# A change to a kernel

A Trainium2 kernel in raw Bass. Each change is traced through the code before it is run; then its result is given, and at the end why.

## The inputs

From the reference program:

~~~python
kernel_name = 'mk_gnn_resnorm_d4_gnn_r32_6cab62'
~~~

The reference program's inputs, by name, type and shape:

~~~text
x: float32 [3125, 16]
src: int32 [103125]
dst: int32 [103125]
edge_attr_16: float32 [103125, 16]
edge_type_8: int32 [103125]
edge_type_90: int32 [103125]
edge_weight: float32 [103125]
L0_gnn_weight: float32 [16]
L0_gnn_self_loop_weight: float32 []
L1_gnn_W_l: float32 [16, 16]
L1_gnn_b_l: float32 [16]
L1_gnn_W_r: float32 [16, 16]
L2_gnn_edge_emb: float32 [8, 256]
L2_gnn_w_ih: float32 [48, 16]
L2_gnn_w_hh: float32 [48, 16]
L2_gnn_b_ih: float32 [48]
L2_gnn_b_hh: float32 [48]
L3_gnn_Ws: float32 [16, 16]
L3_gnn_Wa: float32 [1, 48]
L3_gnn_weight: float32 [30, 16, 16]
L3_gnn_w_comp: float32 [90, 30]
~~~

## The kernel

This version passes the check below. Parts that the changes do not touch are left out, as marked.

~~~python
import concourse.bass as bass
from concourse import mybir
from contextlib import ExitStack
NODES, EDGES, D = 3125, 103125, 16
P = 128
HI = -(-NODES // P)
GROUPS = 5
BLOCKS = HI // GROUPS
SPAN = BLOCKS * P
PADDED = HI * P
TILES = -(-EDGES // P)
T = 13
FULL = EDGES // (P * T) * T
TAIL = EDGES - FULL * P
BATCHES = TILES // T
TURNS = BATCHES // 2
TYPES, RELS, BASES = 8, 90, 30
PARTS = 3
ROW3 = D + 1
CUT = 30
COLS = [PARTS * D + 1, PARTS * D, PARTS * D, PARTS * 2 * D]
STRIDE = [256, 256, 256, 512]
BANKS = [3, 3, 3, 5]
STAGES = 8
EPS = 1e-5
BY_DMA = [5, 5, 9, 9]
PICKS = [T - n for n in BY_DMA]
PICKED = max(PICKS)
TYPED = PICKS[2]
HALF = 4
CODES = [1, 1, 2, 2]
GD = GROUPS * D
STEP2 = -(-NODES * 2 * P * T // EDGES)
STEP1 = STEP2 // 2
MARGIN = (P - STEP1) // 2
SPREAD = MARGIN + PADDED + 1
class Steps:
    def __init__(self, sem):
        self.sem, self.base, self.at, self.turn = sem, 0, 0, None
    def mark(self, ins):
        ins.then_inc(self.sem, 1)
        self.at += 1
    def value(self):
        return self.base + self.at + (0 if self.turn is None else self.turn)
def gnn_kernel(nc, a, tables, out):
    fp32, bf16, fp16, i32 = mybir.dt.float32, mybir.dt.bfloat16, mybir.dt.float16, mybir.dt.int32
    ALU, ACT, AX = mybir.AluOpType, mybir.ActivationFunctionType, mybir.AxisListType
    assert BATCHES * T == TILES and TURNS * 2 == BATCHES and BLOCKS * GROUPS == HI
    with ExitStack() as ctx:
        def sb(name, shape, dt=fp32):
            return ctx.enter_context(nc.sbuf_tensor(name, shape, dt))
        def sem(name):
            return ctx.enter_context(nc.semaphore(name))
        rows = [sb(f"row_number{k}", [P, TILES]) for k in range(3)]
        code = sb("code", [P, TILES])
        in_group = sb("in_group", [P, TILES, GROUPS], bf16)
# ... lines 57 to 59 left out
        row_ring = sb("row_ring", [P, 2, T], i32)
        code_ring = sb("code_ring", [P, 2, T])
        gathered_rows = sb("gathered_rows", [P, 2, T, ROW3])
        onehot = sb("onehot", [P, 2, T, BLOCKS * P], bf16)
        moving = sb("moving", [P, 2, T * GROUPS * COLS[3]], bf16)
# ... lines 65 to 73 left out
        lookup = room[:, 0:2 * GROUPS * PICKED * P].rearrange("p (q j e) -> p q j e", q=2, j=GROUPS)
        near_onehot = room[:, 2 * GROUPS * PICKED * P:(2 * GROUPS * PICKED + 2 * T) * P].rearrange("p (q t c) -> p q t c", q=2, t=T)
        code_all = moving[:, :, 0:PICKED * P].bitcast(fp16)
        masked = moving[:, 0, PICKED * P:PICKED * P + 2 * PICKED * GD].bitcast(fp32)
        at = PICKED * P + 2 * PICKED * GD
        product = moving[:, 0, at:at + 2 * TYPED * D * D].bitcast(fp32)
        type_all = moving[:, 1, PICKED * P:(PICKED + 2 * TYPED) * P].bitcast(fp16).rearrange("p (q e) -> p q e", q=2)
        at = (PICKED + 2 * TYPED) * P
        type_lookup = moving[:, 1, at:at + 2 * TYPED * P].rearrange("p (q e) -> p q e", q=2)
        gates = moving[:, 0, 0:2 * HI * 4 * D].bitcast(fp32).rearrange("p (h c) -> p h c", h=HI)
        type_f = [moving[:].rearrange("p q c -> p (q c)")[:, 2 * k * TILES:2 * (k + 1) * TILES].bitcast(fp32) for k in range(2)]
        source_x = sb("source_x", [P, TYPED, D])
        source_tmp = sb("source_tmp", [P, TYPED, D])
        type_raw = [sb("emb_rows", [TYPES, D * D]), sb("wrel_by_rel", [RELS, D * D])]
        type_rest = sb("type_rest", [RELS, D * D])
        type_parts = [sb("emb_parts", [TYPES, PARTS, D * D], bf16), sb("wrel_parts", [RELS, PARTS, D * D], bf16)]
        spread = sb("spread", [P, SPREAD])
        xparts = sb("xparts", [P, BLOCKS, PARTS, GD], bf16)
        fold = sb("fold", [2 * PARTS * D, 2 * D])
        fold1 = sb("fold1", [COLS[0], D + 1])
        block_code = sb("block_code", [P, GROUPS])
        bounds = sb("bounds", [P, 2])
        ones = sb("ones", [P, 1])
        far = sb("far", [1, 1], i32)
        parts = sb("parts", [P, 2, T * COLS[3]], bf16)
# ... lines 99 to 114 left out
        count = sb("count", [P, BLOCKS * P], fp16)
# ... lines 116 to 135 left out
        sums = ctx.enter_context(nc.psum_tensor("sums", [P, 5 * 512], fp32))
        nodes = ctx.enter_context(nc.psum_tensor("nodes", [P, 3, 512], fp32))
# ... lines 138 to 145 left out
        ring_ready = sem("ring_ready")
        gathered = [[sem(f"gathered{k}_{q}") for q in range(2)] for k in range(4)]
        taken = sem("taken")
        moving_ready = sem("moving_ready")
        added = sem("added")
# ... lines 151 to 174 left out
        far_ready = sem("far_ready")
# ... lines 176 to 178 left out
        code_all_ready = [sem(f"code_all_ready{q}") for q in range(2)]
        types_ready = sem("types_ready")
        type_parts_ready = sem("type_parts_ready")
        by_rel_loaded = sem("by_rel_loaded")
        lookup_ready = sem("lookup_ready")
        picked = sem("picked")
        mask_done = sem("mask_done")
        picked_taken = sem("picked_taken")
        window_taken = sem("window_taken")
# ... lines 188 to 190 left out
        def sums_of(layer):
            return sums[:, 0:BLOCKS * STRIDE[layer]].rearrange("p (j c) -> p j c", j=BLOCKS)
        def by_group(t):
            return t.rearrange("p (a j) d -> p j a d", j=BLOCKS)
        def part_of(layer, lo):
            c = COLS[layer]
            return sums_of(layer)[:, :, 0:GROUPS * c].rearrange("p j (a c) -> p j a c", a=GROUPS)[:, :, :, lo:lo + D]
        x = cat[:, :, 0:D]
        XPOSE = -(-HI // 4)
        GATES = -(-HI // 8)
# ... lines 201 to 203 left out
        order += [f"l2_xpose{g}" for g in range(XPOSE)] + [f"l2_gates{g}" for g in range(GATES)]
        order += [f"t3_xpose{g}" for g in range(XPOSE)] + [f"t3_rows{h}_{c}" for h in range(HI) for c in range(3)]
        fill_no = {n: k for k, n in enumerate(order)}
        def picked_at(layer, q, t):
            banks = PICKS[layer] // HALF
            return 512 * (banks * q + t // HALF) + GD * (t % HALF)
        def picked_rows(layer, q):
            banks = PICKS[layer] // HALF
            return (sums[:, 512 * banks * q:512 * banks * (q + 1)].rearrange("p (k c) -> p k c", k=banks)[:, :, 0:HALF * GD]
                    .rearrange("p k (r d) -> p k r d", d=D))
        def matrices(q):
            return sums[:, 1024:2048] if q == 0 else nodes[:, 1:3, :].rearrange("p k c -> p (k c)")
        def window_sums(q, c):
            return sums[0:c, 2048:2048 + P] if q == 0 else nodes[0:c, 0, 0:P]
        def folded(h, d):
            at = 512 * (h // T) + d * (h % T) if d == 2 * D else d * h
            return sums[:, at:at + d]
        def bank(name):
            return nodes[:, fill_no[name] % 3, :]
        def four(g):
            return range(4 * g, min(4 * g + 4, HI))
# ... lines 225 to 227 left out
            def load_edges(tile, name, s, width=1):
                sp.dma_start(tile[:, 0:FULL * width], a[name]).then_inc(s, 16)
                whole = TAIL // T
                sp.dma_start(tile[0:whole, FULL * width:TILES * width],
                             a[name + "_tail"][0:whole * T * width].rearrange("(p t) -> p t", p=whole)).then_inc(s, 16)
                sp.dma_start(tile[whole:whole + 1, FULL * width:(FULL + TAIL - whole * T) * width],
                             a[name + "_tail"][whole * T * width:TAIL * width].rearrange("(p t) -> p t", p=1)).then_inc(s, 16)
# ... lines 235 to 274 left out
                def send(b, q):
                    at = b * (T * P) + BY_DMA[layer] * P
                    sp.dma_start(code_all[:, q, 0:n], tables["codes"][bass.ds(at, n)].partition_broadcast(P)).then_inc(code_all_ready[q], 16)
                    if CODES[layer] == 2:
                        at = at + (layer - 1) * TILES * P
                        sp.dma_start(type_all[:, q, 0:n], tables["codes"][bass.ds(at, n)].partition_broadcast(P)).then_inc(code_all_ready[q], 16)
# ... lines 281 to 310 left out
        def _(pool):
            nc.gpsimd.iota(count_i[:], pattern=[[1, BLOCKS * P]], base=0, channel_multiplier=0).then_inc(iota_done, 1)
            nc.gpsimd.iota(diff[:], pattern=[[1, P]], base=0, channel_multiplier=-1,
                           allow_small_or_imprecise_dtypes=True).then_inc(iota_done, 1)
            nc.gpsimd.iota(starts, pattern=[[STEP2, TURNS], [STEP1, 2], [0, T]], base=-MARGIN,
                           channel_multiplier=0).then_inc(starts_done, 1)
            pool.wait_ge(far_ready, 1)
            is_far = pool.alloc_register("is_far_pool")
            pool.reg_load(is_far, far[0:1, 0:1])
            def gather(layer, tiles):
                table = (a["x"], tables["rows1"], tables["rows2"], tables["rows3"])[layer]
                width = ROW3 if layer == 3 else D
                with pool.Fori(0, TURNS) as i:
                    for q in range(2):
                        pool.wait_ge(ring_ready, i * 2 + (layer * BATCHES + q + 1))
                        pool.sem_inc(pool_turn, 1)
                        for t in range(tiles):
                            nc.gpsimd.indirect_dma_start(
                                gathered_rows[:, q, t, 0:width], None, table,
                                bass.IndirectOffsetOnAxis(row_ring[:, q, t:t + 1], 0)).then_inc(gathered[layer][q], 16)
            for layer in range(4):
                if layer == 1:
                    pool.wait_ge(table1_saved, 16)
                if layer == 2:
                    pool.wait_ge(table2_saved, 16)
                if layer == 3:
                    for s in range(STAGES):
                        pool.wait_ge(table3_saved[s], 16 * len(range(s, HI, STAGES)))
                with pool.If_eq(is_far, 0):
                    gather(layer, BY_DMA[layer])
                with pool.Else():
                    gather(layer, T)
        @block.scalar
        def _(act):
            def evacuate(name, dst, src, done, value):
                act.wait_ge(filled, fill_no[name] + 1)
                nc.scalar.copy(dst, src).then_inc(done, 1)
                act.wait_ge(done, value)
                act.sem_inc(emptied[fill_no[name] % 3], 1)
            def transpose_out(step, rows, base):
                for g in range(XPOSE):
                    n = 128 * len(four(g))
                    evacuate(f"{step}_xpose{g}", catT[0:rows, 512 * g:512 * g + n],
                             bank(f"{step}_xpose{g}")[0:rows, 0:n], catT_ready, base + g + 1)
            def feed(layer):
                numbers = rows[max(0, layer - 1)]
                with act.Fori(0, TURNS) as i:
                    for q in range(2):
                        act.wait_ge(taken, i * 2 + (layer * BATCHES + q + 1))
                        nc.scalar.copy(row_ring[:, q, :], numbers[:, bass.ds(i * (2 * T) + q * T, T)]).then_inc(act_step, 1)
                        nc.scalar.copy(code_ring[:, q, :], code[:, bass.ds(i * (2 * T) + q * T, T)]).then_inc(act_step, 1)
                        act.wait_ge(act_step, i * 4 + (layer * 2 * BATCHES + 2 * q + 2))
                        act.sem_inc(ring_ready, 1)
            def root(k):
                act.wait_ge(var_ready, k)
                nc.scalar.activation(var[:], var[:], ACT.Sqrt, bias=eps[:], scale=1.0 / D).then_inc(std_ready, 1)
            evacuate("wrel", wrel_rows[:], bank("wrel")[0:RELS, 0:D * D], wrel_out, 1)
            def codes_out(k):
                last, n = TILES % P, -(-TILES // P) - 5
                evacuate(f"codes{k}_0", codesT[:, k, 0:4, :].rearrange("t c p -> t (c p)"), bank(f"codes{k}_0"), codesT_part, 2 * k + 1)
                b = bank(f"codes{k}_1")
                act.wait_ge(filled, fill_no[f"codes{k}_1"] + 1)
                nc.scalar.copy(codesT[:, k, 4:4 + n, :].rearrange("t c p -> t (c p)"), b[:, 0:n * P])
                nc.scalar.copy(codesT[0:last, k, 4 + n, :], b[0:last, n * P:(n + 1) * P]).then_inc(codesT_part, 1)
                act.wait_ge(codesT_part, 2 * k + 2)
                act.sem_inc(emptied[fill_no[f"codes{k}_1"] % 3], 1)
            for k in range(3):
                codes_out(k)
            act.wait_ge(edges_ready[0], 1)
            feed(0)
            root(1)
            act.wait_ge(edges_ready[1], 1)
            feed(1)
            transpose_out("l1", 2 * D, 0)
# ... lines 385 to 410 left out
        def _(dve):
            step = Steps(dve_step)
            def link(ins):
                step.mark(ins)
                dve.wait_ge(step.sem, step.value())
            V = nc.vector
# ... lines 417 to 449 left out
            def split_by_span(f, group, rest):
                link(V.tensor_scalar(group, f, float(SPAN), None, ALU.is_ge))
                for k in range(2, GROUPS):
                    link(V.scalar_tensor_tensor(group, f, float(SPAN * k), group, ALU.is_ge, ALU.add))
                link(V.scalar_tensor_tensor(rest, group, -float(SPAN), f, ALU.mult, ALU.add))
# ... lines 455 to 459 left out
            def empty(name, ins_of):
                dve.wait_ge(filled, fill_no[name] + 1)
                link(ins_of(bank(name)))
                dve.sem_inc(emptied[fill_no[name] % 3], 1)
# ... lines 464 to 507 left out
            dve.wait_ge(x_loaded, 32)
            dve.sem_inc(taken, 2)
            dve.sem_inc(picked_taken, 2)
            dve.sem_inc(window_taken, 2)
            def tiles_of(b, lo=0, hi=T):
                return bass.ds(b * T + lo, hi - lo)
            def cut_message(layer, b, q, wait_rows, step, between, done):
                gap = [0]
                def link(ins):
                    step.mark(ins)
                    value = step.value()
                    between(gap[0])
                    gap[0] += 1
                    dve.wait_ge(step.sem, value)
                c, d = COLS[layer], 2 * D if layer == 3 else D
                par = parts[:, q, 0:T * c].rearrange("p (t c) -> p t c", t=T)
                msg = got = gathered_rows[:, q, :, 0:D]
                if layer == 0:
                    step.mark(V.memset(par[:, :, c - 1], 1.0))
                if layer == 2:
                    link(V.tensor_tensor(attr_tmp[:], attr[:, tiles_of(b), :],
                                         score_wide[:, 1, :].unsqueeze(1).to_broadcast([P, T, D]), ALU.mult))
                    step.mark(V.tensor_reduce(attr_score[:, tiles_of(b)], attr_tmp[:], AX.X, ALU.add))
                wait_rows()
                if layer == 0:
                    msg = message[:, :, 0:D]
                    link(V.tensor_tensor(msg, got, edge_w[:, tiles_of(b)].unsqueeze(2).to_broadcast([P, T, D]), ALU.mult))
                if layer == 3:
                    msg = message[:]
                    step.mark(V.tensor_tensor(score[:], gathered_rows[:, q, :, D], attr_score[:, tiles_of(b)], ALU.add))
                    link(V.tensor_copy(message[:, :, 0:D], got))
                    link(V.tensor_tensor(message[:, :, D:2 * D], got, score[:].unsqueeze(2).to_broadcast([P, T, D]), ALU.mult))
                link(V.tensor_copy(par[:, :, 0:d], msg))
                link(V.tensor_tensor(rest[:, :, 0:d], msg, par[:, :, 0:d], ALU.subtract))
                dve.sem_inc(taken, 1)
                link(V.tensor_copy(par[:, :, d:2 * d], rest[:, :, 0:d]))
                last = V.tensor_tensor(par[:, :, 2 * d:3 * d], rest[:, :, 0:d], par[:, :, d:2 * d], ALU.subtract)
                if done:
                    last.then_inc(done, 1)
                else:
                    link(last)
                return par
            def loop_of(step, turns, body):
                step.base, step.at = step.base + step.at, 0
                probe = marks_of[body.layer_kind]
                with dve.Fori(0, turns) as i:
                    step.turn = i * probe
                    body(i)
                assert step.at == probe, (body.layer_kind, step.at)
                step.base, step.at, step.turn = step.base + turns * probe, 0, None
            def far_scatter(layer):
                c = COLS[layer]
                def turn(i):
                    for q in range(2):
                        b = i * 2 + q
                        now = b + (layer * BATCHES + 1)
                        dve.wait_ge(ring_ready, now)
                        dve.wait_ge(added, now)
                        for t in range(T):
                            V.tensor_scalar(onehot[:, q, t, :], count[:], code_ring[:, q, t:t + 1], None, ALU.is_equal)
                        par = cut_message(layer, b, q,
                                          lambda: dve.wait_ge(gathered[layer][q], i * (16 * T) + 16 * T), away,
                                          lambda n: None, None)
                        V.tensor_tensor(moving[:, q, 0:T * GROUPS * c].rearrange("p (t a c) -> p t a c", t=T, a=GROUPS),
                                        par.unsqueeze(2).to_broadcast([P, T, GROUPS, c]),
                                        in_group[:, tiles_of(b), :].unsqueeze(3).to_broadcast([P, T, GROUPS, c]),
                                        ALU.mult).then_inc(moving_ready, 1)
                turn.layer_kind = ("far", layer)
                loop_of(away, TURNS, turn)
                dve.wait_ge(sums_ready, layer + 1)
                step_ = away
                d = 2 * D if layer == 3 else D
                def link(ins):
                    step_.mark(ins)
                    dve.wait_ge(step_.sem, step_.value())
# ... lines 583 to 590 left out
            def near_scatter(layer):
                c, by_dma, n = COLS[layer], BY_DMA[layer], PICKS[layer]
                per_load = 16 * CODES[layer]
                loads = sum(16 * k * TURNS for k in CODES[:layer])
                banks = n // HALF
                types = (TYPES, RELS)[layer - 2]
                def link(ins):
                    near.mark(ins)
                    dve.wait_ge(near.sem, near.value())
                def look_up(b, q, turn):
                    dve.wait_ge(code_all_ready[q], turn * per_load + (loads + per_load))
                    if CODES[layer] == 2:
                        V.tensor_scalar(type_lookup[0:types, q, 0:n * P], type_all[0:types, q, 0:n * P],
                                        block_code[0:types, 0:1], None, ALU.is_equal)
                    for j in range(BLOCKS):
                        last = V.tensor_scalar(lookup[:, q, j, 0:n * P], code_all[:, q, 0:n * P], block_code[:, j:j + 1], None, ALU.is_equal)
                    last.then_inc(lookup_ready, 1)
                def windows(b, q, lo=0, hi=T):
                    if lo == 0:
                        dve.wait_ge(ring_ready, b + (layer * BATCHES + 1))
                    for t in range(lo, hi):
                        V.tensor_scalar(near_onehot[:, q, t, :], count[:, 0:P], code_ring[:, q, t:t + 1], None, ALU.is_equal)
                def send(b, q, turn, following):
                    steps = {0: 6, 1: 5, 2: 8, 3: 9}[layer]
                    def some(k):
                        if following:
                            windows(b + 1, 1 - q, k * T // steps, (k + 1) * T // steps)
                    dve.wait_ge(picked, b + (layer * BATCHES + 1))
                    group = in_group[:, tiles_of(b, by_dma), :].rearrange("p t a -> p (t a)")
                    mask = masked[:, 0:n * GD]
                    V.tensor_tensor(mask.rearrange("p (k r d) -> p k r d", k=banks, d=D), picked_rows(layer, q),
                                    group.rearrange("p (k r) -> p k r", k=banks).unsqueeze(3)
                                    .to_broadcast([P, banks, HALF * GROUPS, D]), ALU.mult).then_inc(mask_done, 1)
                    some(0)
                    dve.wait_ge(mask_done, b + (layer * BATCHES + 1))
                    row = gathered_rows[:, q, by_dma:T, 0:D] if layer < 2 else source_x[:]
                    near.mark(V.tensor_reduce(row, mask.rearrange("p (t a d) -> p t d a", t=n, a=GROUPS), AX.X, ALU.add))
                    value = near.value()
                    some(1)
                    dve.wait_ge(near.sem, value)
                    ahead = 2
                    if layer >= 2:
                        near.mark(V.tensor_tensor(product.rearrange("p (t o i) -> p t o i", t=n, o=D),
                                                  matrices(q).rearrange("p (t o i) -> p t o i", t=n, o=D),
                                                  source_x[:].unsqueeze(2).to_broadcast([P, n, D, D]), ALU.mult))
                        value = near.value()
                        if layer == 3:
                            near.mark(V.tensor_tensor(source_tmp[:], source_x[:],
                                                      score_wide[:, 0, :].unsqueeze(1).to_broadcast([P, n, D]), ALU.mult))
                            value = near.value()
                        some(2)
                        dve.wait_ge(near.sem, value)
                        dve.sem_inc(picked_taken, 1)
                        if layer == 3:
                            near.mark(V.tensor_reduce(gathered_rows[:, q, by_dma:T, D], source_tmp[:], AX.X, ALU.add))
                        near.mark(V.tensor_reduce(gathered_rows[:, q, by_dma:T, 0:D].rearrange("p t o -> p t o"),
                                                  product.rearrange("p (t o i) -> p t o i", t=n, o=D), AX.X, ALU.add))
                        value = near.value()
                        some(3)
                        dve.wait_ge(near.sem, value)
                        ahead = 4
                    else:
                        dve.sem_inc(picked_taken, 1)
                    cut_message(layer, b, q, lambda: dve.wait_ge(gathered[layer][q], turn * (16 * by_dma) + 16 * by_dma), near,
                                lambda k: some(ahead + k), moving_ready)
                def add_window(b, q, turn):
                    dve.wait_ge(added, b + (layer * BATCHES + 3))
                    at = bass.ds(turn * STEP2 + q * STEP1, P)
                    V.tensor_tensor(spread[0:c, at], spread[0:c, at], window_sums(q, c), ALU.add).then_inc(window_taken, 1)
                part = [xparts[:, :, k, :].rearrange("p j (a d) -> p j a d", a=GROUPS) for k in range(PARTS)]
                link(V.tensor_copy(part[0], by_group(x)))
                link(V.tensor_tensor(by_group(square[:]), by_group(x), part[0], ALU.subtract))
                link(V.tensor_copy(part[1], by_group(square[:])))
                link(V.tensor_tensor(part[2], by_group(square[:]), part[1], ALU.subtract))
                look_up(0, 0, 0)
                windows(0, 0)
                look_up(1, 1, 0)
                send(0, 0, 0, True)
                def turn(i):
                    look_up(i * 2 + 2, 0, i + 1)
                    add_window(i * 2, 0, i)
                    send(i * 2 + 1, 1, i, True)
                    look_up(i * 2 + 3, 1, i + 1)
                    add_window(i * 2 + 1, 1, i)
                    send(i * 2 + 2, 0, i + 1, True)
                turn.layer_kind = ("near", layer)
                loop_of(near, TURNS - 1, turn)
                add_window(BATCHES - 2, 0, TURNS - 1)
                send(BATCHES - 1, 1, TURNS - 1, False)
                add_window(BATCHES - 1, 1, TURNS - 1)
                dve.wait_ge(window_taken, (layer + 1) * BATCHES + 2)
                dve.sem_inc(spread_ready, 1)
                dve.wait_ge(sums_ready, layer + 1)
# ... lines 684 to 692 left out
                    if layer == 0:
                        link(V.tensor_copy(inv_count[:], b[:, :, D]))
                dve.sem_inc(sums_taken, 1)
            marks_of = {("far", 0): 12, ("far", 1): 8, ("far", 2): 12, ("far", 3): 14,
                        ("near", 0): 12, ("near", 1): 8, ("near", 2): 16, ("near", 3): 22}
            def scatter(layer):
                with dve.If_eq(is_far, 0):
                    near_scatter(layer)
                with dve.Else():
                    far_scatter(layer)
            def wide(t, n=D):
                return t.unsqueeze(1).to_broadcast([P, HI, n])
            def each(t):
                return t.unsqueeze(2).to_broadcast([P, HI, D])
            def norm(layer, ready):
                link(V.tensor_reduce(mean[:], y[:], AX.X, ALU.add))
                link(V.tensor_scalar(mean[:], mean[:], 1.0 / D, None, ALU.mult))
                link(V.tensor_tensor(y[:], y[:], each(mean[:]), ALU.subtract))
                link(V.tensor_tensor(square[:], y[:], y[:], ALU.mult))
                V.tensor_reduce(var[:], square[:], AX.X, ALU.add).then_inc(var_ready, 1)
                dve.wait_ge(std_ready, layer + 1)
                link(V.reciprocal(mean[:], var[:]))
                link(V.tensor_tensor(x, y[:], each(mean[:]), ALU.mult))
                dve.sem_inc(cat_ready, 1)
# ... lines 717 to 779 left out
        def _(pe):
            def start(name):
                n = fill_no[name]
                if n >= 3:
                    pe.wait_ge(emptied[n % 3], n // 3)
                return bank(name)
            def transpose(step, rows):
                for g in range(XPOSE):
                    b = start(f"{step}_xpose{g}")
                    for k, h in enumerate(four(g)):
                        last = nc.tensor.transpose(b[0:rows, k * P:(k + 1) * P], cat[:, h, 0:rows], ident[:])
                    last.then_inc(filled, 1)
# ... lines 792 to 807 left out
            def near_scatter(layer):
                c, n = COLS[layer], PICKS[layer]
                def pick(b, q):
                    pe.wait_ge(lookup_ready, b + (layer * BATCHES + 1))
                    pe.wait_ge(picked_taken, b + (layer * BATCHES + 1))
                    for t in range(n if layer >= 2 else 0):
                        for k in range(PARTS):
                            types = (TYPES, RELS)[layer - 2]
                            nc.tensor.matmul(matrices(q)[:, t * D * D:(t + 1) * D * D], type_lookup[0:types, q, t * P:(t + 1) * P],
                                             type_parts[layer - 2][:, k, :], start=k == 0, stop=k == PARTS - 1)
                    for t in range(n):
                        at = picked_at(layer, q, t)
                        for j in range(BLOCKS):
                            for k in range(PARTS):
                                last = nc.tensor.matmul(sums[:, at:at + GD], lookup[:, q, j, t * P:(t + 1) * P], xparts[:, j, k, :],
                                                        start=j == 0 and k == 0, stop=j == BLOCKS - 1 and k == PARTS - 1)
                    last.then_inc(picked, 1)
                def add(b, q):
                    pe.wait_ge(moving_ready, b + (layer * BATCHES + 1))
                    pe.wait_ge(window_taken, b + (layer * BATCHES + 1))
                    for t in range(T):
                        last = nc.tensor.matmul(window_sums(q, c), parts[:, q, t * c:(t + 1) * c], near_onehot[:, q, t, :],
                                                start=t == 0, stop=t == T - 1)
                    last.then_inc(added, 1)
                pick(0, 0)
                with pe.Fori(0, TURNS - 1) as i:
                    pick(i * 2 + 1, 1)
                    add(i * 2, 0)
                    pick(i * 2 + 2, 0)
                    add(i * 2 + 1, 1)
                pick(BATCHES - 1, 1)
                add(BATCHES - 2, 0)
                add(BATCHES - 1, 1)
                pe.wait_ge(spread_ready, layer + 1)
                d = {0: D + 1, 3: 2 * D}.get(layer, D)
                f = fold[:] if layer == 3 else fold1[0:c, 0:d]
                for h in range(HI):
                    last = nc.tensor.matmul(folded(h, d), spread[0:c, MARGIN + h * P:MARGIN + (h + 1) * P], f,
                                            start=True, stop=True)
                last.then_inc(sums_ready, 1)
            def scatter(layer):
                if layer:
                    pe.wait_ge(sums_taken, layer)
                with pe.If_eq(is_far, 0):
                    near_scatter(layer)
                with pe.Else():
                    far_scatter(layer)
# ... lines 855 to 861 left out
            def codes(k, numbers):
                for g in range(2):
                    b = start(f"codes{k}_{g}")
                    for m, t in enumerate(range(4 * g * P, min(4 * (g + 1) * P, TILES), P)):
                        n = min(P, TILES - t)
                        last = nc.tensor.transpose(b[0:n, m * P:(m + 1) * P], numbers[:, t:t + n], ident[:])
                    last.then_inc(filled, 1)
# ... lines 869 to 921 left out
def kernel(**inputs):
# ... lines 923 to 928 left out
    def give(name, x):
        x = _np.ascontiguousarray(x)
        arrays[f"in_{name}"] = x
        given[name] = nc.dram_tensor(f"in_{name}", x.shape, _mybir.dt.from_np(x.dtype), kind="ExternalInput").ap()
# ... lines 933 to 950 left out
    tables = {
        "wrel": nc.dram_tensor("wrel_flat", (RELS * D * D,), f32).ap(),
        "codes": nc.dram_tensor("edge_codes", (3 * TILES * P,), _mybir.dt.float16).ap(),
        "rows1": nc.dram_tensor("rows1", (PADDED, D), f32).ap(),
        "rows2": nc.dram_tensor("rows2", (PADDED * TYPES, D), f32).ap(),
        "rows3": nc.dram_tensor("rows3", (PADDED * RELS, ROW3), f32).ap(),
    }
    out = nc.dram_tensor("out_0", (NODES, D), f32, kind="ExternalOutput").ap()
# ... lines 959 to 962 left out
~~~

## The check

Each version is built for the chip and then run in the instruction-level simulator with its race detector on. The run must end, and the outputs must be finite and agree with the reference within bounds. A version can fail by a data race, a semaphore race, a deadlock, NaN or inf, wrong values, a read of memory that it has not written, or a refusal by the build. The simulator fills memory that was never written with NaN and refuses most reads of bytes that still belong to an earlier tile.

## Change 1, to the kernel above

~~~diff
--- before.py
+++ after.py
@@ -23,11 +23,12 @@
 BANKS = [3, 3, 3, 5]
 STAGES = 8
 EPS = 1e-5
-BY_DMA = [5, 5, 9, 9]
+BY_DMA = [5, 5, 8, 8]
 PICKS = [T - n for n in BY_DMA]
 PICKED = max(PICKS)
 TYPED = PICKS[2]
-HALF = 4
+PICK_BANKS = [2, 2, 1, 1]
+PICK_STEP = [128, 128, 80, 80]
 CODES = [1, 1, 2, 2]
 GD = GROUPS * D
 STEP2 = -(-NODES * 2 * P * T // EDGES)
@@ -80,6 +81,8 @@
         type_all = moving[:, 1, PICKED * P:(PICKED + 2 * TYPED) * P].bitcast(fp16).rearrange("p (q e) -> p q e", q=2)
         at = (PICKED + 2 * TYPED) * P
         type_lookup = moving[:, 1, at:at + 2 * TYPED * P].rearrange("p (q e) -> p q e", q=2)
+        at += 2 * TYPED * P
+        distance = moving[:, 1, at:at + T * P]
         gates = moving[:, 0, 0:2 * HI * 4 * D].bitcast(fp32).rearrange("p (h c) -> p h c", h=HI)
         type_f = [moving[:].rearrange("p q c -> p (q c)")[:, 2 * k * TILES:2 * (k + 1) * TILES].bitcast(fp32) for k in range(2)]
         source_x = sb("source_x", [P, TYPED, D])
@@ -180,6 +183,10 @@
         types_ready = sem("types_ready")
         type_parts_ready = sem("type_parts_ready")
         by_rel_loaded = sem("by_rel_loaded")
+        windows_ready = sem("windows_ready")
+        near_act_step = sem("near_act_step")
+        matrices_ready = sem("matrices_ready")
+        matrices_taken = sem("matrices_taken")
         lookup_ready = sem("lookup_ready")
         picked = sem("picked")
         mask_done = sem("mask_done")
@@ -204,17 +211,12 @@
         order += [f"l2_xpose{g}" for g in range(XPOSE)] + [f"l2_gates{g}" for g in range(GATES)]
         order += [f"t3_xpose{g}" for g in range(XPOSE)] + [f"t3_rows{h}_{c}" for h in range(HI) for c in range(3)]
         fill_no = {n: k for k, n in enumerate(order)}
-        def picked_at(layer, q, t):
-            banks = PICKS[layer] // HALF
-            return 512 * (banks * q + t // HALF) + GD * (t % HALF)
         def picked_rows(layer, q):
-            banks = PICKS[layer] // HALF
-            return (sums[:, 512 * banks * q:512 * banks * (q + 1)].rearrange("p (k c) -> p k c", k=banks)[:, :, 0:HALF * GD]
-                    .rearrange("p k (r d) -> p k r d", d=D))
-        def matrices(q):
-            return sums[:, 1024:2048] if q == 0 else nodes[:, 1:3, :].rearrange("p k c -> p (k c)")
+            at, n, step = 512 * PICK_BANKS[layer] * q, PICKS[layer], PICK_STEP[layer]
+            return sums[:, at:at + n * step].rearrange("p (t c) -> p t c", t=n)[:, :, 0:GD]
+        matrices = sums[:, 1024:1024 + TYPED * D * D]
         def window_sums(q, c):
-            return sums[0:c, 2048:2048 + P] if q == 0 else nodes[0:c, 0, 0:P]
+            return nodes[0:c, q, 0:P]
         def folded(h, d):
             at = 512 * (h // T) + d * (h % T) if d == 2 * D else d * h
             return sums[:, at:at + d]
@@ -317,12 +319,14 @@
             pool.wait_ge(far_ready, 1)
             is_far = pool.alloc_register("is_far_pool")
             pool.reg_load(is_far, far[0:1, 0:1])
-            def gather(layer, tiles):
+            def gather(layer, tiles, near):
                 table = (a["x"], tables["rows1"], tables["rows2"], tables["rows3"])[layer]
                 width = ROW3 if layer == 3 else D
                 with pool.Fori(0, TURNS) as i:
                     for q in range(2):
                         pool.wait_ge(ring_ready, i * 2 + (layer * BATCHES + q + 1))
+                        if near:
+                            pool.wait_ge(taken, i * 2 + (layer * BATCHES + q + 1))
                         pool.sem_inc(pool_turn, 1)
                         for t in range(tiles):
                             nc.gpsimd.indirect_dma_start(
@@ -337,9 +341,9 @@
                     for s in range(STAGES):
                         pool.wait_ge(table3_saved[s], 16 * len(range(s, HI, STAGES)))
                 with pool.If_eq(is_far, 0):
-                    gather(layer, BY_DMA[layer])
+                    gather(layer, BY_DMA[layer], True)
                 with pool.Else():
-                    gather(layer, T)
+                    gather(layer, T, False)
         @block.scalar
         def _(act):
             def evacuate(name, dst, src, done, value):
@@ -352,7 +356,42 @@
                     n = 128 * len(four(g))
                     evacuate(f"{step}_xpose{g}", catT[0:rows, 512 * g:512 * g + n],
                              bank(f"{step}_xpose{g}")[0:rows, 0:n], catT_ready, base + g + 1)
+            near = Steps(near_act_step)
+            def near_feed(layer):
+                numbers = rows[max(0, layer - 1)]
+                def fill(b, q):
+                    near.mark(nc.scalar.copy(row_ring[:, q, :], numbers[:, bass.ds(b * T, T)]))
+                    near.mark(nc.scalar.copy(code_ring[:, q, :], code[:, bass.ds(b * T, T)]))
+                    act.wait_ge(near.sem, near.value())
+                    act.sem_inc(ring_ready, 1)
+                def windows(b, q):
+                    act.wait_ge(added, b + (layer * BATCHES + 1))
+                    for t in range(T):
+                        last = nc.scalar.activation(distance[:, t * P:(t + 1) * P], count[:, 0:P], ACT.Abs,
+                                                    bias=code_ring[:, q, t:t + 1], scale=-1.0)
+                    near.mark(last)
+                    act.wait_ge(near.sem, near.value())
+                    nc.scalar.activation(near_onehot[:, q, :, :].rearrange("p t c -> p (t c)"), distance, ACT.Relu,
+                                         bias=1.0, scale=-1.0).then_inc(windows_ready, 1)
+                fill(0, 0)
+                windows(0, 0)
+                fill(1, 1)
+                near.base, near.at = near.base + near.at, 0
+                with act.Fori(0, TURNS - 1) as i:
+                    near.turn = i * 6
+                    for q in range(2):
+                        windows(i * 2 + 1 + q, 1 - q)
+                        act.wait_ge(gathered[layer][q], i * (16 * BY_DMA[layer]) + 16 * BY_DMA[layer])
+                        fill(i * 2 + 2 + q, q)
+                assert near.at == 6
+                near.base, near.at, near.turn = near.base + 6 * (TURNS - 1), 0, None
+                windows(BATCHES - 1, 1)
             def feed(layer):
+                with act.If_eq(is_far, 0):
+                    near_feed(layer)
+                with act.Else():
+                    far_feed(layer)
+            def far_feed(layer):
                 numbers = rows[max(0, layer - 1)]
                 with act.Fori(0, TURNS) as i:
                     for q in range(2):
@@ -376,6 +415,9 @@
                 act.sem_inc(emptied[fill_no[f"codes{k}_1"] % 3], 1)
             for k in range(3):
                 codes_out(k)
+            act.wait_ge(far_ready, 1)
+            is_far = act.alloc_register("is_far_act")
+            act.reg_load(is_far, far[0:1, 0:1])
             act.wait_ge(edges_ready[0], 1)
             feed(0)
             root(1)
@@ -508,6 +550,7 @@
             dve.wait_ge(x_loaded, 32)
             dve.sem_inc(taken, 2)
             dve.sem_inc(picked_taken, 2)
+            dve.sem_inc(matrices_taken, 1)
             dve.sem_inc(window_taken, 2)
             def tiles_of(b, lo=0, hi=T):
                 return bass.ds(b * T + lo, hi - lo)
@@ -522,8 +565,6 @@
                 c, d = COLS[layer], 2 * D if layer == 3 else D
                 par = parts[:, q, 0:T * c].rearrange("p (t c) -> p t c", t=T)
                 msg = got = gathered_rows[:, q, :, 0:D]
-                if layer == 0:
-                    step.mark(V.memset(par[:, :, c - 1], 1.0))
                 if layer == 2:
                     link(V.tensor_tensor(attr_tmp[:], attr[:, tiles_of(b), :],
                                          score_wide[:, 1, :].unsqueeze(1).to_broadcast([P, T, D]), ALU.mult))
@@ -547,6 +588,9 @@
                 else:
                     link(last)
                 return par
+            def count_column():
+                for q in range(2):
+                    V.memset(parts[:, q, 0:T * COLS[0]].rearrange("p (t c) -> p t c", t=T)[:, :, COLS[0] - 1], 1.0)
             def loop_of(step, turns, body):
                 step.base, step.at = step.base + step.at, 0
                 probe = marks_of[body.layer_kind]
@@ -572,6 +616,8 @@
                                         par.unsqueeze(2).to_broadcast([P, T, GROUPS, c]),
                                         in_group[:, tiles_of(b), :].unsqueeze(3).to_broadcast([P, T, GROUPS, c]),
                                         ALU.mult).then_inc(moving_ready, 1)
+                if layer == 0:
+                    count_column()
                 turn.layer_kind = ("far", layer)
                 loop_of(away, TURNS, turn)
                 dve.wait_ge(sums_ready, layer + 1)
@@ -592,67 +638,62 @@
                 c, by_dma, n = COLS[layer], BY_DMA[layer], PICKS[layer]
                 per_load = 16 * CODES[layer]
                 loads = sum(16 * k * TURNS for k in CODES[:layer])
-                banks = n // HALF
                 types = (TYPES, RELS)[layer - 2]
+                lookups = BLOCKS + CODES[layer] - 1
+                gaps = {0: 6, 1: 5, 2: 8, 3: 9}[layer]
                 def link(ins):
                     near.mark(ins)
                     dve.wait_ge(near.sem, near.value())
-                def look_up(b, q, turn):
-                    dve.wait_ge(code_all_ready[q], turn * per_load + (loads + per_load))
-                    if CODES[layer] == 2:
-                        V.tensor_scalar(type_lookup[0:types, q, 0:n * P], type_all[0:types, q, 0:n * P],
-                                        block_code[0:types, 0:1], None, ALU.is_equal)
-                    for j in range(BLOCKS):
-                        last = V.tensor_scalar(lookup[:, q, j, 0:n * P], code_all[:, q, 0:n * P], block_code[:, j:j + 1], None, ALU.is_equal)
-                    last.then_inc(lookup_ready, 1)
-                def windows(b, q, lo=0, hi=T):
-                    if lo == 0:
-                        dve.wait_ge(ring_ready, b + (layer * BATCHES + 1))
-                    for t in range(lo, hi):
-                        V.tensor_scalar(near_onehot[:, q, t, :], count[:, 0:P], code_ring[:, q, t:t + 1], None, ALU.is_equal)
+                def look_up(b, q, turn, lo=0, hi=lookups):
+                    if lo == 0 and hi:
+                        dve.wait_ge(code_all_ready[q], turn * per_load + (loads + per_load))
+                    for k in range(lo, hi):
+                        if k < BLOCKS:
+                            last = V.tensor_scalar(lookup[:, q, k, 0:n * P], code_all[:, q, 0:n * P],
+                                                   block_code[:, k:k + 1], None, ALU.is_equal)
+                        else:
+                            last = V.tensor_scalar(type_lookup[0:types, q, 0:n * P], type_all[0:types, q, 0:n * P],
+                                                   block_code[0:types, 0:1], None, ALU.is_equal)
+                        if k == lookups - 1:
+                            last.then_inc(lookup_ready, 1)
                 def send(b, q, turn, following):
-                    steps = {0: 6, 1: 5, 2: 8, 3: 9}[layer]
                     def some(k):
                         if following:
-                            windows(b + 1, 1 - q, k * T // steps, (k + 1) * T // steps)
-                    dve.wait_ge(picked, b + (layer * BATCHES + 1))
-                    group = in_group[:, tiles_of(b, by_dma), :].rearrange("p t a -> p (t a)")
+                            look_up(b + 2, q, turn + 1, -(-k * lookups // gaps), -(-(k + 1) * lookups // gaps))
+                    def link(ins, k):
+                        near.mark(ins)
+                        value = near.value()
+                        some(k)
+                        dve.wait_ge(near.sem, value)
+                    now = b + (layer * BATCHES + 1)
+                    dve.wait_ge(picked, now)
                     mask = masked[:, 0:n * GD]
-                    V.tensor_tensor(mask.rearrange("p (k r d) -> p k r d", k=banks, d=D), picked_rows(layer, q),
-                                    group.rearrange("p (k r) -> p k r", k=banks).unsqueeze(3)
-                                    .to_broadcast([P, banks, HALF * GROUPS, D]), ALU.mult).then_inc(mask_done, 1)
+                    V.tensor_tensor(mask.rearrange("p (t a d) -> p t a d", t=n, a=GROUPS),
+                                    picked_rows(layer, q).rearrange("p t (a d) -> p t a d", a=GROUPS),
+                                    in_group[:, tiles_of(b, by_dma), :].unsqueeze(3).to_broadcast([P, n, GROUPS, D]),
+                                    ALU.mult).then_inc(picked_taken, 1)
                     some(0)
-                    dve.wait_ge(mask_done, b + (layer * BATCHES + 1))
+                    dve.wait_ge(picked_taken, now + 2)
                     row = gathered_rows[:, q, by_dma:T, 0:D] if layer < 2 else source_x[:]
-                    near.mark(V.tensor_reduce(row, mask.rearrange("p (t a d) -> p t d a", t=n, a=GROUPS), AX.X, ALU.add))
-                    value = near.value()
-                    some(1)
-                    dve.wait_ge(near.sem, value)
-                    ahead = 2
+                    link(V.tensor_reduce(row, mask.rearrange("p (t a d) -> p t d a", t=n, a=GROUPS), AX.X, ALU.add), 1)
+                    used = 2
                     if layer >= 2:
-                        near.mark(V.tensor_tensor(product.rearrange("p (t o i) -> p t o i", t=n, o=D),
-                                                  matrices(q).rearrange("p (t o i) -> p t o i", t=n, o=D),
-                                                  source_x[:].unsqueeze(2).to_broadcast([P, n, D, D]), ALU.mult))
-                        value = near.value()
                         if layer == 3:
                             near.mark(V.tensor_tensor(source_tmp[:], source_x[:],
                                                       score_wide[:, 0, :].unsqueeze(1).to_broadcast([P, n, D]), ALU.mult))
-                            value = near.value()
+                        dve.wait_ge(matrices_ready, b + ((layer - 2) * BATCHES + 1))
+                        V.tensor_tensor(product.rearrange("p (t o i) -> p t o i", t=n, o=D),
+                                        matrices.rearrange("p (t o i) -> p t o i", t=n, o=D),
+                                        source_x[:].unsqueeze(2).to_broadcast([P, n, D, D]), ALU.mult).then_inc(matrices_taken, 1)
                         some(2)
-                        dve.wait_ge(near.sem, value)
-                        dve.sem_inc(picked_taken, 1)
+                        dve.wait_ge(matrices_taken, b + ((layer - 2) * BATCHES + 2))
                         if layer == 3:
                             near.mark(V.tensor_reduce(gathered_rows[:, q, by_dma:T, D], source_tmp[:], AX.X, ALU.add))
-                        near.mark(V.tensor_reduce(gathered_rows[:, q, by_dma:T, 0:D].rearrange("p t o -> p t o"),
-                                                  product.rearrange("p (t o i) -> p t o i", t=n, o=D), AX.X, ALU.add))
-                        value = near.value()
-                        some(3)
-                        dve.wait_ge(near.sem, value)
-                        ahead = 4
-                    else:
-                        dve.sem_inc(picked_taken, 1)
+                        link(V.tensor_reduce(gathered_rows[:, q, by_dma:T, 0:D],
+                                             product.rearrange("p (t o i) -> p t o i", t=n, o=D), AX.X, ALU.add), 3)
+                        used = 4
                     cut_message(layer, b, q, lambda: dve.wait_ge(gathered[layer][q], turn * (16 * by_dma) + 16 * by_dma), near,
-                                lambda k: some(ahead + k), moving_ready)
+                                lambda k: some(used + k), moving_ready)
                 def add_window(b, q, turn):
                     dve.wait_ge(added, b + (layer * BATCHES + 3))
                     at = bass.ds(turn * STEP2 + q * STEP1, P)
@@ -662,22 +703,23 @@
                 link(V.tensor_tensor(by_group(square[:]), by_group(x), part[0], ALU.subtract))
                 link(V.tensor_copy(part[1], by_group(square[:])))
                 link(V.tensor_tensor(part[2], by_group(square[:]), part[1], ALU.subtract))
+                if layer == 0:
+                    count_column()
                 look_up(0, 0, 0)
-                windows(0, 0)
                 look_up(1, 1, 0)
                 send(0, 0, 0, True)
+                send(1, 1, 0, True)
                 def turn(i):
-                    look_up(i * 2 + 2, 0, i + 1)
-                    add_window(i * 2, 0, i)
-                    send(i * 2 + 1, 1, i, True)
-                    look_up(i * 2 + 3, 1, i + 1)
-                    add_window(i * 2 + 1, 1, i)
-                    send(i * 2 + 2, 0, i + 1, True)
+                    for q in range(2):
+                        add_window(i * 2 + q, q, i)
+                        send(i * 2 + 2 + q, q, i + 1, True)
                 turn.layer_kind = ("near", layer)
-                loop_of(near, TURNS - 1, turn)
-                add_window(BATCHES - 2, 0, TURNS - 1)
-                send(BATCHES - 1, 1, TURNS - 1, False)
-                add_window(BATCHES - 1, 1, TURNS - 1)
+                loop_of(near, TURNS - 2, turn)
+                for q in range(2):
+                    add_window(BATCHES - 4 + q, q, TURNS - 2)
+                    send(BATCHES - 2 + q, q, TURNS - 1, False)
+                for q in range(2):
+                    add_window(BATCHES - 2 + q, q, TURNS - 1)
                 dve.wait_ge(window_taken, (layer + 1) * BATCHES + 2)
                 dve.sem_inc(spread_ready, 1)
                 dve.wait_ge(sums_ready, layer + 1)
@@ -693,8 +735,8 @@
                     if layer == 0:
                         link(V.tensor_copy(inv_count[:], b[:, :, D]))
                 dve.sem_inc(sums_taken, 1)
-            marks_of = {("far", 0): 12, ("far", 1): 8, ("far", 2): 12, ("far", 3): 14,
-                        ("near", 0): 12, ("near", 1): 8, ("near", 2): 16, ("near", 3): 22}
+            marks_of = {("far", 0): 10, ("far", 1): 8, ("far", 2): 12, ("far", 3): 14,
+                        ("near", 0): 10, ("near", 1): 8, ("near", 2): 14, ("near", 3): 20}
             def scatter(layer):
                 with dve.If_eq(is_far, 0):
                     near_scatter(layer)
@@ -810,32 +852,39 @@
                 def pick(b, q):
                     pe.wait_ge(lookup_ready, b + (layer * BATCHES + 1))
                     pe.wait_ge(picked_taken, b + (layer * BATCHES + 1))
-                    for t in range(n if layer >= 2 else 0):
-                        for k in range(PARTS):
-                            types = (TYPES, RELS)[layer - 2]
-                            nc.tensor.matmul(matrices(q)[:, t * D * D:(t + 1) * D * D], type_lookup[0:types, q, t * P:(t + 1) * P],
-                                             type_parts[layer - 2][:, k, :], start=k == 0, stop=k == PARTS - 1)
                     for t in range(n):
-                        at = picked_at(layer, q, t)
                         for j in range(BLOCKS):
                             for k in range(PARTS):
-                                last = nc.tensor.matmul(sums[:, at:at + GD], lookup[:, q, j, t * P:(t + 1) * P], xparts[:, j, k, :],
+                                last = nc.tensor.matmul(picked_rows(layer, q)[:, t, :], lookup[:, q, j, t * P:(t + 1) * P], xparts[:, j, k, :],
                                                         start=j == 0 and k == 0, stop=j == BLOCKS - 1 and k == PARTS - 1)
                     last.then_inc(picked, 1)
+                def pick_matrices(b, q):
+                    if layer < 2:
+                        return
+                    types = (TYPES, RELS)[layer - 2]
+                    pe.wait_ge(matrices_taken, b + ((layer - 2) * BATCHES + 1))
+                    for t in range(n):
+                        for k in range(PARTS):
+                            last = nc.tensor.matmul(matrices[:, t * D * D:(t + 1) * D * D], type_lookup[0:types, q, t * P:(t + 1) * P],
+                                                    type_parts[layer - 2][:, k, :], start=k == 0, stop=k == PARTS - 1)
+                    last.then_inc(matrices_ready, 1)
                 def add(b, q):
+                    pe.wait_ge(windows_ready, b + (layer * BATCHES + 1))
+                    pe.wait_ge(window_taken, b + (layer * BATCHES + 1))
                     pe.wait_ge(moving_ready, b + (layer * BATCHES + 1))
-                    pe.wait_ge(window_taken, b + (layer * BATCHES + 1))
                     for t in range(T):
                         last = nc.tensor.matmul(window_sums(q, c), parts[:, q, t * c:(t + 1) * c], near_onehot[:, q, t, :],
                                                 start=t == 0, stop=t == T - 1)
                     last.then_inc(added, 1)
                 pick(0, 0)
+                pick_matrices(0, 0)
+                pick(1, 1)
                 with pe.Fori(0, TURNS - 1) as i:
-                    pick(i * 2 + 1, 1)
-                    add(i * 2, 0)
-                    pick(i * 2 + 2, 0)
-                    add(i * 2 + 1, 1)
-                pick(BATCHES - 1, 1)
+                    for q in range(2):
+                        pick_matrices(i * 2 + 1 + q, 1 - q)
+                        pick(i * 2 + 2 + q, q)
+                        add(i * 2 + q, q)
+                pick_matrices(BATCHES - 1, 1)
                 add(BATCHES - 2, 0)
                 add(BATCHES - 1, 1)
                 pe.wait_ge(spread_ready, layer + 1)
~~~

### Trace

1. Hunks in order.
- `BY_DMA` becomes [5,5,8,8], so `PICKS` is [8,8,5,5]; `PICK_BANKS` and `PICK_STEP` replace `HALF`.
- `distance` is a new bf16 view in `moving[:, 1]`.
- Four semaphores are added.
- `picked_rows`, `matrices` (now one copy) and `window_sums` move in PSUM.
- Pool's near gathers also wait on `taken`.
- ACT gains `near_feed`, which fills the rings and builds `near_onehot`, and loads `is_far`.
- DVE primes `matrices_taken`; `count_column` replaces the memset per batch; `look_up` is spread over the gaps of `send`; the loop runs TURNS-2 times; `marks_of` changes.
- PE splits out `pick_matrices` and reorders its loop.

2. Sizes. HI=25, BLOCKS=5, TILES=806, BATCHES=62, TURNS=31. A half of `moving` holds 13*5*96=6240. `masked` takes 1024..2304 and `product` 2304..4864. In half 1, `type_all` is 1024..2304, `type_lookup` 2304..3584 and `distance` 3584..5248. `gates` ends at 3200 and `type_f` at 3224, both in half 0. No overlap among `code_all`, `masked`, `product`, `type_all`, `type_lookup` and `distance`.

3. PSUM. In layers 0 and 1, q=0 takes columns 0..1024 and q=1 takes 1024..2048. Tiles step by 128, four to a bank, so no 80-column output crosses a bank. In layers 2 and 3, the picks use 0..400 and 512..912, and `matrices` uses 1024..2304 in banks 2 to 4, with 256-column outputs that cross nothing. Windows use `nodes` banks 0 and 1. Groups within a bank run one after another, so a later start flag clears only the bits of closed groups.

4. Can PE write a bank that DVE reads? `pick(b+2)` needs `picked_taken` at layer*62+b+3. Priming gives 2 and the mask instruction of b completes the count. `add(b)` needs `window_taken` at b+1 with priming 2, so b=2 follows `add_window(0)`. `pick_matrices(1)` needs `matrices_taken` 2, which is priming 1 plus product 0. All three increments ride on the reading instruction or follow it.

5. Window banks against earlier fills: layers 0 and 1 now write `nodes` bank 1 without an `emptied` wait. `add` waits `windows_ready`, issued by ACT after `codes_out`, which itself waits for evacuation copies; it also waits `moving_ready`, behind DVE's linked `empty` reads. Earlier fills evacuated by either engine are covered. Later fills follow `spread_ready`, which is behind the last `window_taken` wait.

6. ACT counts. The prologue marks 2+1+2=5. Each q marks 1+2, so the loop marks 6, matching `near.turn = i * 6` and the assert. Trips 0..29 make windows 1..60 and fills 2..61; the epilogue makes window 61. That is 62 `windows_ready` and 62 `ring_ready` per layer, as waited on.

7. Ring reuse. `fill(2,0)` waits `gathered[layer][0]` at 16*by, so batch 0's gathers have read `row_ring`. `code_ring[0]` was last read by `windows(0,0)`, whose last Abs was waited on. Trip 29, q=1 waits for batch 59 and fills 61. The next layer's `fill(0,0)` comes, for layer 1, after `root(1)`, which follows DVE's gathered waits.

8. Could dropping ACT's `taken` wait let Pool overwrite rows being read, or mix increments on `gathered`? Batch b+2 waits `taken` at b+3, which is priming 2 plus the increment of `cut_message(b)`. That increment follows DVE's wait on gathered b and the subtraction. Closed for both.

9. `near_onehot[q]` reuse: `windows(b)` waits `added` at b+1. `add_window` waits b+3 for batch b, and the initial count of 2 that this implies is in left-out lines. So `windows(2)` waits 3, meaning add 0 has completed. `distance` has one copy: between Relu(b) and the next Abs stands a fill with its wait, later on the same strict FIFO.

10. Values: distances are integers; bf16 keeps 0 and 1 exactly and larger ones stay above 1. Relu(1-d) gives 1 only at equality. Both ops write SBUF; `code_ring` is a [P,1] fp32 bias. The Relu's `bias=1.0` is a plain constant, which the Trainium skill allows as an immediate in ACTIVATE.

11. Look-up spreading. Layer 2: six look-ups over eight gaps, boundaries ceil(6k/8) = 0,1,2,3,3,4,5,6,6. Layer 3: ceil(6k/9) = 0,1,2,2,3,4,4,5,6,6. Layer 0: 0,1,2,3,4,5,5. Only k=0 has lo 0, and its hi is 1, so the code wait occurs once. The type look-up falls in gap 6 or 7, after `matrices_ready` for b, so it does not overwrite `type_lookup` under PE. The block look-ups follow the `picked` wait. The last one carries `lookup_ready`, and it is the type one in layers 2 and 3.

12. Gap and mark counts. Layer 0: 2 gaps plus 4 links is 6; marks 5 per send, 10 per trip. Layer 1: 5 gaps, marks 4, 8 per trip. Layer 2: 4+4 gaps; marks 1+1+5=7, so 14. Layer 3: 4+5 gaps; marks 1+1+1+1+6=10, so 20. Far 0 loses one memset per batch, 12 to 10. The table agrees.

13. DVE loop ends. Trips 0..28 send 2..59 and look up 4..61. The tail adds windows 58 and 59 at turn 29, sends 60 and 61 at turn 30, then adds 60 and 61. Each batch appears once. `parts[q]` for b+2 is written after `add_window(b)` has waited on `added`.

14. Deadlock? PE runs pick 0, matrices 0, pick 1, matrices 1 (needs product 0), pick 2 (needs look-up 2, inside send 0), add 0 (needs send 0 and window 0), matrices 2 (needs product 1). DVE's send 0 needs only pick 0, matrices 0, gathers 0 and codes 2. Send 1 needs matrices 1. `add_window(0)` needs add 0. ACT's window 2 needs add 0, and fill 2 precedes it. The middle trips repeat this and trip 29 ends with pick 61 and add 59. SP's waits for codes are left out; the printed look-up increments keep their count and order.

15. Layer 3's `source_tmp` is read after `matrices_taken`, carried by the next DVE instruction after its producer. That increment comes later on the same in-order engine, so the producer is covered. `score` reads column D after the linked reduce that follows it.

16. `count_column` sets column 48 of both halves before the first send; layer 0 parts cover 0..47, so it survives every batch. It precedes the first `moving_ready`.

17. New ACT accesses include `count` and `near_onehot`, a view of `room`. DVE used to write the window one-hots after its own setup; ACT now does so after `edges_ready[0]` and `far_ready`. The writer of `count` and some other uses of `room` are in left-out lines; nothing printed shows a conflict.

18. Weighing. No printed line gives a fault. The riskiest new access is ACT's write of `near_onehot[q]`, closed against PE by `act.wait_ge(added, b + (layer * BATCHES + 1))`. What remains is an unseen alias of `room` at a layer start, which would be a race. The forecast is that the version passes.

Verdict before the run: it passes the check (chance of passing: 75 in 100).

### Result

The version failed with a data race.

~~~text
RaceCondition: Single-core race (core 0)
READ(spread) without proper synchronization with prior op WRITE(spread) which is DVE instruction #878, but this READ is only synchronized with DVE instructions through #877.
Prior Instruction I-2474 : DVE TensorTensor wait:S[added]>=63 out=[dt.float32@spread_set+3030:[[3240, 49], [1, 128]]] in=[dt.float32@spread_set+3030:[[3240, 49], [1, 128]], dt.float32@nodes_set:[[1536, 49], [1, 128]]] op=AluOpType.add  update:S[window_taken]++1
Current Instruction I-2476 : DVE TensorTensor wait:S[added]>=64 out=[dt.float32@spread_set+3080:[[3240, 49], [1, 128]]] in=[dt.float32@spread_set+3080:[[3240, 49], [1, 128]], dt.float32@nodes_set+512:[[1536, 49], [1, 128]]] op=AluOpType.add  update:S[window_taken]++1
~~~

## Trying a fix

Both instructions are DVE adds in layer 0. The prior one waits `added` at 63, which is `add_window(60, 0, 30)`, at column 30*101 = 3030. The current one waits 64, which is `add_window(61, 1, 30)`, at 3080. Each takes 128 columns, so 78 are shared, and the second reads spread values the first may not have landed. Its wait does not cover the first add: DVE is known through #877, and the prior add is #878. The old tail put `send(BATCHES - 1, 1, TURNS - 1, False)` between them, and its waits covered the first add. The change's last `for q in range(2):` puts them back to back. Elsewhere a send still stands between. A repair can wait for the first add's own increment: 2 primed plus 61 makes (layer + 1) * 62 + 1.

~~~diff
--- before.py
+++ after.py
@@ -721,5 +721,5 @@
                 for q in range(2):
                     add_window(BATCHES - 2 + q, q, TURNS - 1)
-                dve.wait_ge(window_taken, (layer + 1) * BATCHES + 2)
+                    dve.wait_ge(window_taken, (layer + 1) * BATCHES + 1 + q)
                 dve.sem_inc(spread_ready, 1)
                 dve.wait_ge(sums_ready, layer + 1)
~~~

For q=0 the wait asks for 63 in layer 0, reached exactly when the add of batch 60 completes, and the add of batch 61 is issued after it. For q=1 it asks for 64, the old final count before `spread_ready`. No increment is added, so no count shifts, and each wait asks for a count that the adds issued before it reach, so no deadlock arises. The remaining risk is a second fault in layers 1 to 3, which the stop in layer 0 hid, mainly around `matrices` or an unseen use of `room`. Chance of passing: 82 in 100.

The patched version passed the check.

The run confirms that ordering the last two window additions removes the reported race, and that no second fault shows in the later layers of this check; the patched version was not run on a chip. The patch cures the fault. Its wait at q=1 is the final wait, moved into the loop; the one at q=0 is new. No other printed place needs mending.

## Why change 1 failed

By the Trainium skill's VectorE page, program order does not make a read after a write on the same engine safe; here the order has to come from a wait that cannot be met before the writer has completed, or from an explicit drain. Before the change, waits on later DVE instructions inside the `send` gave that order. The page measured stale tails when the next DVE op reads what the last one wrote. Whether a chip would return stale sums here was not run.

The trace in hindsight. Step 13 stopped short, though what it says is true. It listed "sends 60 and 61 at turn 30, then adds 60 and 61" and checked that "Each batch appears once". It never compared the address ranges of neighbouring additions, and it never asked which wait orders one addition after the other. The line that gives the ranges, `at = bass.ds(turn * STEP2 + q * STEP1, P)`, is printed.

Step 4 treated `window_taken` purely as PE's permission to reuse a bank. Step 18 then chose `near_onehot` as the riskiest access and left a race open only behind left-out lines. Its sentence "No printed line gives a fault" is false, because the new tail is printed too. The trace named no fault at all.

To carry over. When a reordering takes away what stood between a VectorE instruction that writes and a later one that reads, as at this loop tail, compute both address ranges. If they overlap, find between them an explicit drain or a wait that cannot be met before the first has completed. The wait may count the first one's own increment, as in the patch, or that of a later VectorE instruction, as the waits in `send` do.
